# Outer chunk loops of the selective-scan block on the scalar and tensor engines

A Trainium2 kernel in raw Bass, reviewed for correctness before it was run.

## The reference

~~~python
import numpy as np
import jax
import jax.numpy as jnp
def _softmax(x, axis=-1):
    return jax.nn.softmax(x, axis=axis)
def _gelu(x):
    return jax.nn.gelu(x, approximate=True)
def _silu(x):
    return jax.nn.silu(x)
def _sigmoid(x):
    return jax.nn.sigmoid(x)
def _layernorm(x, axis=-1, eps=1e-05):
    m = jnp.mean(x, axis=axis, keepdims=True)
    v = jnp.var(x, axis=axis, keepdims=True)
    return (x - m) / jnp.sqrt(v + eps)
def _scatter_add(tgt, idx, src, axis=0):
    return tgt.at[idx].add(src)
def _segment_sum(src, seg, n):
    return jax.ops.segment_sum(src, seg, n)
kernel_name = 'mk_macaron_d1_jaxref_r8_a8f6b9'
def setup_inputs(seed: int=0):
    np.random.seed(seed)
    _w = jnp.asarray
    def _L0_attn_setup():
        import jax, jax.numpy as jnp
        import numpy as np
        B, L = (2, 512)
        D_MODEL, D_INNER, D_STATE, D_CONV, DT_RANK = (128, 256, 16, 4, 64)
        EPS = 1e-05
        key = jax.random.key(seed)
        ks = jax.random.split(key, 8)
        s = lambda k, shape, scale=0.02: jax.random.normal(k, shape, jnp.float32) * scale
        A_init = jnp.tile(jnp.arange(1, D_STATE + 1, dtype=jnp.float32), (D_INNER, 1))
        return {'x': jax.random.normal(ks[0], (B, L, D_MODEL), jnp.float32), 'W_in': s(ks[1], (D_MODEL, 2 * D_INNER)), 'conv_w': s(ks[2], (D_INNER, D_CONV), 0.2), 'conv_b': jnp.zeros((D_INNER,), jnp.float32), 'W_x': s(ks[3], (D_INNER, DT_RANK + 2 * D_STATE)), 'W_dt': s(ks[4], (DT_RANK, D_INNER), 0.1), 'b_dt': jnp.full((D_INNER,), -4.6, jnp.float32), 'A_log': jnp.log(A_init), 'D_skip': jnp.ones((D_INNER,), jnp.float32), 'W_out': s(ks[5], (D_INNER, D_MODEL)), 'ln_g': jnp.ones((D_MODEL,), jnp.float32), 'ln_b': jnp.zeros((D_MODEL,), jnp.float32)}
    _L0_attn_in = _L0_attn_setup()
    def _L0_ffn_setup():
        import jax, jax.numpy as jnp
        import numpy as np
        B, S, DIM, FFN, E = (4, 256, 128, 512, 8)
        key = jax.random.key(seed)
        k0, k1, k2, k3 = jax.random.split(key, 4)
        scale = 0.02
        return {'hidden_states': jax.random.normal(k0, (B, S, DIM), jnp.float32), 'router_w': jax.random.normal(k1, (DIM, E), jnp.float32) * scale, 'router_b': jnp.zeros((E,), jnp.float32), 'w1': jax.random.normal(k2, (E, DIM, 2 * FFN), jnp.float32) * scale, 'w2': jax.random.normal(k3, (E, FFN, DIM), jnp.float32) * scale}
    _L0_ffn_in = _L0_ffn_setup()
    _d = {'L0_attn_x': _L0_attn_in['x'], 'L0_attn_W_in': _L0_attn_in['W_in'], 'L0_attn_conv_w': _L0_attn_in['conv_w'], 'L0_attn_conv_b': _L0_attn_in['conv_b'], 'L0_attn_W_x': _L0_attn_in['W_x'], 'L0_attn_W_dt': _L0_attn_in['W_dt'], 'L0_attn_b_dt': _L0_attn_in['b_dt'], 'L0_attn_A_log': _L0_attn_in['A_log'], 'L0_attn_D_skip': _L0_attn_in['D_skip'], 'L0_attn_W_out': _L0_attn_in['W_out'], 'L0_attn_ln_g': _L0_attn_in['ln_g'], 'L0_attn_ln_b': _L0_attn_in['ln_b'], 'L0_ffn_router_w': _L0_ffn_in['router_w'], 'L0_ffn_router_b': _L0_ffn_in['router_b'], 'L0_ffn_w1': _L0_ffn_in['w1'], 'L0_ffn_w2': _L0_ffn_in['w2']}
    _x0 = _d['L0_attn_x']
    _d['L0_attn_x'] = jax.random.normal(jax.random.fold_in(jax.random.key(seed), 1), (2, 1024, 128), dtype=_x0.dtype)
    del _x0
    return _d
def reference(L0_attn_x, L0_attn_W_in, L0_attn_conv_w, L0_attn_conv_b, L0_attn_W_x, L0_attn_W_dt, L0_attn_b_dt, L0_attn_A_log, L0_attn_D_skip, L0_attn_W_out, L0_attn_ln_g, L0_attn_ln_b, L0_ffn_router_w, L0_ffn_router_b, L0_ffn_w1, L0_ffn_w2):
    def _L0_attn_ref(x, W_in, conv_w, conv_b, W_x, W_dt, b_dt, A_log, D_skip, W_out, ln_g, ln_b):
        import jax, jax.numpy as jnp
        import numpy as np
        B, L = (2, 512)
        D_MODEL, D_INNER, D_STATE, D_CONV, DT_RANK = (128, 256, 16, 4, 64)
        EPS = 1e-05
        Bsz, Lseq, _ = x.shape
        xz = x @ W_in
        xc, z = jnp.split(xz, 2, axis=-1)
        xp = jnp.pad(xc, ((0, 0), (D_CONV - 1, 0), (0, 0)))
        xc = sum((xp[:, k:k + Lseq, :] * conv_w[:, k] for k in range(D_CONV))) + conv_b
        xc = jax.nn.silu(xc)
        dbl = xc @ W_x
        dt_r = dbl[..., :DT_RANK]
        Bm = dbl[..., DT_RANK:DT_RANK + D_STATE]
        Cm = dbl[..., DT_RANK + D_STATE:]
        dt = jax.nn.softplus(dt_r @ W_dt + b_dt)
        A = -jnp.exp(A_log)
        def step(h, inps):
            x_t, dt_t, B_t, C_t = inps
            dA = jnp.exp(dt_t[..., None] * A)
            h = dA * h + (dt_t * x_t)[..., None] * B_t[:, None, :]
            y_t = jnp.einsum('bds,bs->bd', h, C_t)
            return (h, y_t)
        h0 = jnp.zeros((Bsz, D_INNER, D_STATE), x.dtype)
        xs = (xc.transpose(1, 0, 2), dt.transpose(1, 0, 2), Bm.transpose(1, 0, 2), Cm.transpose(1, 0, 2))
        _, ys = jax.lax.scan(step, h0, xs)
        y = ys.transpose(1, 0, 2) + xc * D_skip
        y = y * jax.nn.silu(z)
        out = y @ W_out
        mu = out.mean(-1, keepdims=True)
        var = out.var(-1, keepdims=True)
        return (out - mu) / jnp.sqrt(var + EPS) * ln_g + ln_b
    def _L0_ffn_ref(hidden_states, router_w, router_b, w1, w2):
        import jax, jax.numpy as jnp
        import numpy as np
        B, S, DIM, FFN, E = (4, 256, 128, 512, 8)
        b, s, d = hidden_states.shape
        x = hidden_states.reshape(-1, d)
        logits = x @ router_w + router_b
        route = jax.nn.softmax(logits, axis=1)
        max_prob = jnp.max(route, axis=1, keepdims=True)
        max_ind = jnp.argmax(route, axis=1)
        out = jnp.zeros_like(x)
        num_experts = w1.shape[0]
        for e in range(num_experts):
            h = x @ w1[e]
            a, g = jnp.split(h, 2, axis=1)
            y = jax.nn.silu(a) * g @ w2[e]
            out = jnp.where((max_ind == e)[:, None], y, out)
        out = out * max_prob
        return out.reshape(b, s, d)
    x = L0_attn_x
    x = x + 0.5 * _L0_ffn_ref(_layernorm(x, axis=-1), L0_ffn_router_w, L0_ffn_router_b, L0_ffn_w1, L0_ffn_w2)
    x = x + _L0_attn_ref(_layernorm(x, axis=-1), L0_attn_W_in, L0_attn_conv_w, L0_attn_conv_b, L0_attn_W_x, L0_attn_W_dt, L0_attn_b_dt, L0_attn_A_log, L0_attn_D_skip, L0_attn_W_out, L0_attn_ln_g, L0_attn_ln_b)
    x = x + 0.5 * _L0_ffn_ref(_layernorm(x, axis=-1), L0_ffn_router_w, L0_ffn_router_b, L0_ffn_w1, L0_ffn_w2)
    return x
_drawn_inputs = setup_inputs
def setup_inputs(seed=0):
    import zlib
    import numpy as np
    out = dict(_drawn_inputs(seed))
    spreads = {'L0_attn_conv_b': (0.0, 0.1),
     'L0_attn_b_dt': (-4.599999904632568, 0.6),
     'L0_attn_D_skip': (1.0, 0.2),
     'L0_attn_ln_g': (1.0, 0.2),
     'L0_attn_ln_b': (0.0, 0.1),
     'L0_ffn_router_b': (0.0, 0.8)}
    factors = {'L0_attn_W_x': 8.0,
     'L0_attn_W_dt': 8.0,
     'L0_attn_A_log': 8.0,
     'L0_ffn_router_w': 8.0,
     'L0_ffn_w1': 8.0,
     'L0_ffn_w2': 8.0}
    for name, (base, spread) in spreads.items():
        noise = np.random.default_rng([zlib.crc32(name.encode()), seed]).standard_normal(out[name].shape)
        drawn = base * np.exp(spread * noise) if base else spread * noise
        out[name] = jnp.asarray(drawn.astype(out[name].dtype))
    for name, factor in factors.items():
        out[name] = (out[name] * factor).astype(out[name].dtype)
    return out
~~~

## The kernel before

This version passed the check below.

Parts that the change does not touch are left out, as marked.

~~~python
from contextlib import ExitStack
from types import SimpleNamespace
import concourse.bass as bass
from concourse import mybir
ALU = mybir.AluOpType
ACT = mybir.ActivationFunctionType
AX = mybir.AxisListType
F32 = mybir.dt.float32
BF16 = mybir.dt.bfloat16
I32 = mybir.dt.int32
U32 = mybir.dt.uint32
P = 128
EPS = 1e-5
GROUP = 4
def macaron_kernel(nc, x_in, W_in, conv_w, conv_b, W_x, W_dt, b_dt, A_log, D_skip, W_out, ln_g, ln_b,
                   router_w, router_b, w1, w2, out):
    B, L, D = x_in.shape
    N = B * L
    NT = N // P
    NG = NT // GROUP
    E = router_w.shape[1]
    F = w2.shape[1]
    FC = F // P
    DI = W_out.shape[0]
    NH = DI // P
    S = A_log.shape[1]
    TAPS = conv_w.shape[1]
    R = W_dt.shape[0]
    CH = 512
    NC = N // CH
    CPB = L // CH
    SLOT_TILES = (N + E * (P - 1)) // P
    PAD = TAPS - 1
    M_LOADS = 11 + 3 * NH
    ds = bass.ds
    assert D == P and NH == 2 and E == 8 and 2 * S == 32 and SLOT_TILES % 2 == 1
    with ExitStack() as ctx:
        def sb(name, shape, dt=F32):
            return ctx.enter_context(nc.sbuf_tensor(name, shape, dt))
        def sem(name):
            return ctx.enter_context(nc.semaphore(name))
        slot_x = nc.dram_tensor("slot_x", (SLOT_TILES * P, D), F32).ap()
        slot_y = nc.dram_tensor("slot_y", (SLOT_TILES * P, D), F32).ap()
# ... lines 44 to 67 left out
        D_skip_sb = sb("D_skip_sb", [P, NH])
        D_diag = sb("D_diag", [P, NH, P])
        A_sb = sb("A_sb", [P, NH, S])
        neg_A = sb("neg_A", [P, NH * S])
# ... lines 72 to 75 left out
        xnT = sb("xnT", [P, N])
        y_tok = xnT
        stats = sb("stats", [P, NT, 6])
        mean = sb("mean", [P, NT])
# ... lines 80 to 100 left out
        tile_expert = sb("tile_expert", [1, SLOT_TILES], I32)
        phase = sb("phase", [P, NH * B * (PAD + L) + 14 * CH])
        def carve(*shapes):
            views, at = [], 0
# ... lines 105 to 118 left out
        xc_pre, dt_rank, soft_abs, soft_exp, soft_ln, soft_pos, soft_err, bc_rest = carve(
            (P, NH, B, PAD + L), (R, 2, CH), (P, 2, CH), (P, 2, CH), (P, 2, CH), (P, 2, CH), (P, 2, CH), (64, 2, CH))
        H, B_sb, dBx, hC, y_sb, yz = carve(
            (P, 2, NH, CH), (P, 2, CH), (P, 2, NH, CH), (P, 2, NH, CH), (P, NH, CH), (P, 2, NH, CH))
        xc = sb("xc", [P, NH, N])
        silu_z = sb("silu_z", [P, NH, N])
        dt = sb("dt", [P, NH, N])
        dtx = sb("dtx", [P, NH, N])
        carry = sb("carry", [P, S * NH])
        bc_parts = sb("bc_parts", [96, N + CH], BF16)
        psum = ctx.enter_context(nc.psum_tensor("psum", [P, 8, 512], F32))
        loaded_x = sem("loaded_x")
# ... lines 131 to 151 left out
        FF = [ffn_sems("ffn0"), ffn_sems("ffn1")]
        M = SimpleNamespace(**{n: sem(f"m_{n}") for n in (
# ... lines 154 to 156 left out
            "dtx_ready", "bc1_ready", "bc_rest_ready", "bc2_ready", "bc3_ready",
            "B_psum", "B_ready", "C_psum", "dA_ready", "dBx_ready", "scan_done", "hC_ready", "sum_done",
            "carry_clear", "carry_ready", "y_psum", "y_ready", "yz_ready", "o_psum", "o_ready", "pre_ready", "scale_ready", "x_ready")})
        M.norm = norm_sems("m")
        M.out_norm = norm_sems("mo")
        def norm_vector(dve, s, src):
            with dve.Fori(0, NG) as g:
                for k in range(GROUP):
                    j = g * GROUP + k
                    nc.vector.bn_stats(stats[:, ds(j, 1), :].rearrange("p a b -> p (a b)"),
                                       src[:, ds(j * D, D)]).then_inc(s.stats_done, 1)
            dve.wait_ge(s.stats_done, NT)
            mean_even, mean_odd = stats[:, :, 1], stats[:, :, 4]
# ... lines 170 to 178 left out
            dve.wait_ge(s.rstd_ready, 1)
            with dve.Fori(0, NG) as g:
                for k in range(GROUP):
                    j = g * GROUP + k
                    nc.vector.tensor_scalar(xn_tok[:, ds(j * D, D)], src[:, ds(j * D, D)], mean[:, ds(j, 1)],
                                            rstd[:, ds(j, 1)], ALU.subtract, ALU.mult).then_inc(s.xn_ready, 1)
        def chain(dve, instruction):
            dve_count[0] += 1
# ... lines 187 to 191 left out
        def norm_transposes(pe, s):
            for g in range(NG):
                pe.wait_ge(s.xn_ready, GROUP * (g + 1))
                for k in range(GROUP):
                    j = g * GROUP + k
                    nc.tensor.transpose(psum[:, g, k * P:(k + 1) * P], xn_tok[:, j * D:(j + 1) * D],
                                        ident[:]).then_inc(s.xnT_psum, 1)
        def norm_evacuate(act, s):
            for g in range(NG):
                act.wait_ge(s.xnT_psum, GROUP * (g + 1))
                nc.scalar.copy(xnT[:, g * CH:(g + 1) * CH], psum[:, g, :]).then_inc(s.xnT_ready, 1)
        def ffn_sync(sp, f):
            def load(t, k):
                sp.dma_start(xs_sb[:, k, :], slot_x[ds(t * P, P), :]).then_inc(f.xs_loaded[k], 16)
            def store(t, k):
                sp.wait_ge(f.ys_ready, t + 1)
                sp.dma_start(slot_y[ds(t * P, P), :], ys_sb[:, k, :]).then_inc(f.ys_stored[k], 16)
            def step(t, k):
                sp.wait_ge(f.xsT_psum, t)
# ... lines 211 to 214 left out
            load(1, 1)
            with sp.Fori(0, (SLOT_TILES - 3) // 2) as i:
                step(2 * i + 1, 1)
                step(2 * i + 2, 0)
# ... lines 219 to 221 left out
        def ffn_gpsimd(pool, f):
# ... lines 223 to 230 left out
            for j in range(NT):
                nc.gpsimd.indirect_dma_start(y_tok[:, j * D:(j + 1) * D], None, slot_y,
                                             bass.IndirectOffsetOnAxis(ap=slot[:, j:j + 1], axis=0)
                                             ).then_inc(f.gathered, 16)
        def ffn_vector(dve, f):
# ... lines 236 to 278 left out
            def turn(t, k):
                dve.wait_ge(f.xsT_psum, t + 1)
                if not isinstance(t, int) or t >= 2:
                    dve.wait_ge(f.h_g, t - 1)
                nc.vector.tensor_copy(xsT_sb[:, k, :], psum[:, 7, k * P:(k + 1) * P]).then_inc(f.xsT_ready, 1)
            def gate(t, k):
                dve.wait_ge(f.gate_ready, t + 1)
                dve.wait_ge(f.h_g, t + 1)
                if not isinstance(t, int) or t >= 2:
                    dve.wait_ge(f.uT_psum, t - 1)
                nc.vector.tensor_tensor(u_sb[:, k, :], gate_sb[:, k, :], psum[:, 2 * k + 1, :],
                                        ALU.mult).then_inc(f.u_ready, 1)
            def give(t, k):
                dve.wait_ge(f.ys_psum, t + 1)
                if not isinstance(t, int) or t >= 2:
                    dve.wait_ge(f.ys_stored[k], ys_store_count(t, k))
                nc.vector.tensor_copy(ys_sb[:, k, :], psum[:, 6, 0:D]).then_inc(f.ys_ready, 1)
            def ys_store_count(t, k):
                return (t - k) * 8
            def step(t, k):
                turn(t, k)
                gate(t - 1, 1 - k)
                if not isinstance(t, int) or t >= 2:
                    give(t - 2, k)
            turn(0, 0)
            step(1, 1)
            with dve.Fori(1, (SLOT_TILES - 1) // 2) as i:
                dve_pair(step, i)
            step(SLOT_TILES - 1, 0)
# ... lines 308 to 310 left out
            dve.wait_ge(f.gathered, 16 * NT)
            with dve.Fori(0, NG) as g:
                for k in range(GROUP):
                    j = g * GROUP + k
                    nc.vector.scalar_tensor_tensor(out=x_tok[:, ds(j * D, D)], in0=y_tok[:, ds(j * D, D)],
                                                   scalar=half_prob[:, ds(j, 1)], in1=x_tok[:, ds(j * D, D)],
                                                   op0=ALU.mult, op1=ALU.add).then_inc(f.combined, 1)
            dve.wait_ge(f.combined, NT)
# ... lines 319 to 321 left out
        def ffn_scalar(act, f):
            norm_evacuate(act, f.norm)
            act.wait_ge(f.sub_ready, 1)
            nc.scalar.activation(expo[:], logits[:], ACT.Exp).then_inc(f.expo_ready, 1)
            def silu(t, k):
                act.wait_ge(f.h_a, t + 1)
                if not isinstance(t, int) or t >= 2:
                    act.wait_ge(f.u_ready, t - 1)
                nc.scalar.activation(gate_sb[:, k, :], psum[:, 2 * k, :], ACT.Silu).then_inc(f.gate_ready, 1)
            def turned(t, k):
                act.wait_ge(f.uT_psum, t + 1)
                if not isinstance(t, int) or t >= 2:
                    act.wait_ge(f.ys_psum, t - 1)
                nc.scalar.copy(uT_sb[:, k, :], psum[:, 4 + k, :]).then_inc(f.uT_ready, 1)
            def step(t, k):
                silu(t, k)
# ... lines 338 to 340 left out
            step(2, 0)
            with act.Fori(1, (SLOT_TILES - 1) // 2) as i:
                step(2 * i + 1, 1)
                step(2 * i + 2, 0)
            turned(SLOT_TILES - 1, 0)
        def ffn_tensor(pe, f):
            norm_transposes(pe, f.norm)
            for j in range(NT):
                pe.wait_ge(f.norm.xnT_ready, j // GROUP + 1)
                nc.tensor.matmul(psum[:, 4, j * E:(j + 1) * E], xnT[:, j * P:(j + 1) * P], router_sb[:],
                                 start=True, stop=True).then_inc(f.logits_psum, 1)
            pe.wait_ge(f.chosen_ready, 1)
            flat = chosen[:].rearrange("p e j -> p (e j)")
            nc.tensor.matmul(psum[:, 5, 0:E * NT], earlier[:], flat, start=True, stop=True).then_inc(f.prefix_psum, 1)
            nc.tensor.matmul(psum[:, 6, 0:E * NT], ones[:], flat, start=True, stop=True).then_inc(f.prefix_psum, 1)
            pe.wait_ge(loaded_w, 16 * 2 * E)
            pe.wait_ge(f.tile_expert_ready, 1)
            def turn(t, k):
                pe.wait_ge(f.xs_loaded[k], (t - k) * 8 + 16)
                if not isinstance(t, int) or t >= 2:
                    pe.wait_ge(f.xsT_ready, t - 1)
                nc.tensor.transpose(psum[:, 7, k * P:(k + 1) * P], xs_sb[:, k, :], ident[:]).then_inc(f.xsT_psum, 1)
            def expert_of(t):
                return nc.tensor.value_load(tile_expert[0:1, ds(t, 1)], min_val=0, max_val=E - 1)
            def hidden(t, k, part, e):
                bank, done = (2 * k, f.h_a) if part == 0 else (2 * k + 1, f.h_g)
                if part == 0:
                    pe.wait_ge(f.xsT_ready, t + 1)
                if not isinstance(t, int) or t >= 2:
                    if part == 0:
                        pe.wait_ge(f.gate_ready, t - 1)
                    else:
                        pe.wait_ge(f.u_ready, t - 1)
                nc.tensor.matmul(psum[:, bank, :], xsT_sb[:, k, :], w1_sb[:, ds(e * (2 * F) + part * F, F)],
                                 start=True, stop=True).then_inc(done, 1)
            def turn_u(t, k):
                pe.wait_ge(f.u_ready, t + 1)
                if not isinstance(t, int) or t >= 2:
                    pe.wait_ge(f.uT_ready, t - 1)
                for c in range(FC):
                    last = nc.tensor.transpose(psum[:, 4 + k, c * P:(c + 1) * P], u_sb[:, k, c * P:(c + 1) * P], ident[:])
                last.then_inc(f.uT_psum, 1)
            def down(t, k, e):
                pe.wait_ge(f.uT_ready, t + 1)
                if not isinstance(t, int) or t >= 1:
                    pe.wait_ge(f.ys_ready, t)
                for c in range(FC):
                    last = nc.tensor.matmul(psum[:, 6, 0:D], uT_sb[:, k, c * P:(c + 1) * P],
                                            w2_sb[:, ds(e * (FC * D) + c * D, D)], start=(c == 0), stop=(c == FC - 1))
                last.then_inc(f.ys_psum, 1)
            def step(t, k, ahead=True):
                e, e_before = expert_of(t), expert_of(t - 1)
                hidden(t, k, 0, e)
# ... lines 394 to 404 left out
            step(2, 0)
            with pe.Fori(1, (SLOT_TILES - 3) // 2) as i:
                step(2 * i + 1, 1)
                step(2 * i + 2, 0)
            step(SLOT_TILES - 2, 1)
            step(SLOT_TILES - 1, 0, ahead=False)
            turn_u(SLOT_TILES - 1, 0)
            down(SLOT_TILES - 1, 0, expert_of(SLOT_TILES - 1))
        with nc.Block() as block:
            @block.sync
            def _(sp):
# ... lines 416 to 441 left out
            def _(pool):
# ... lines 443 to 462 left out
                for part in range(3):
                    then(nc.gpsimd.affine_select(out=pick_row[:], in_=pick_row[:], compare_op=ALU.not_equal, fill=1.0,
                                                 base=-2 * S * part, pattern=[[-1, 2 * S]], channel_multiplier=1))
                nc.gpsimd.memset(bc_parts[:, N:N + CH], 0.0)
                nc.gpsimd.sem_inc(consts_ready, 1)
                pool.wait_ge(cleared, 16)
                ffn_gpsimd(pool, FF[0])
# ... lines 470 to 476 left out
            def _(act):
                ffn_scalar(act, FF[0])
            @block.tensor
            def _(pe):
                pe.wait_ge(loaded_small, 32)
                pe.wait_ge(consts_ready, 2)
                ffn_tensor(pe, FF[0])
        with nc.Block() as block:
            @block.sync
            def _(sp):
                pass
            @block.gpsimd
            def _(pool):
                nc.gpsimd.memset(xc_pre[:, :, :, 0:PAD], 0.0).then_inc(M.pads_clear, 1)
                norm_pool(pool, M.norm)
                for n in range(NC * NH):
                    pool.wait_ge(M.soft_exp_ready, n + 1)
                    pool.wait_ge(M.round_ready, n + 1)
# ... lines 495 to 501 left out
            def _(dve):
                dve.wait_ge(loaded_m, 16 * M_LOADS)
                norm_vector(dve, M.norm, x_tok)
                for h in range(NH):
                    nc.vector.tensor_scalar(D_diag[:, h, :], ident[:], D_skip_sb[:, h:h + 1], None, ALU.mult
                                            ).then_inc(M.D_diag_ready, 1)
                dve.wait_ge(M.A_exp, 1)
                chain(dve, nc.vector.tensor_scalar(neg_A[:], A_sb[:].rearrange("p h s -> p (h s)"), -1.0, None, ALU.mult))
                dve.wait_ge(M.pads_clear, 1)
                for b in range(B):
                    dve.wait_ge(M.xc_pre_ready, NH * CPB * (b + 1))
                    for tap in range(TAPS):
                        for h in range(NH):
                            shifted = xc_pre[:, h, b, tap:tap + L]
                            acc = xc[:, h, b * L:(b + 1) * L]
                            w = conv_w_sb[:, h, tap:tap + 1]
                            if tap == 0:
# ... lines 519 to 523 left out
                            step.then_inc(M.conv_step, 1)
                for c in range(NC):
                    k = c % 2
                    dve.wait_ge(M.bc1_ready, c + 1)
                    if c >= 2:
                        dve.wait_ge(M.bc2_ready, c - 1)
                    cols = slice(c * CH, (c + 1) * CH)
                    bank = psum[0:64, 4 * k + 1, :]
                    nc.vector.tensor_tensor(bc_rest[:, k, :], bank, bc_parts[0:64, cols], ALU.subtract
                                            ).then_inc(M.bc_rest_ready, 1)
                    for h in range(NH):
# ... lines 535 to 540 left out
                    dve.wait_ge(M.bc2_ready, c + 1)
                    nc.vector.tensor_tensor(bc_parts[0:32, cols], bc_rest[0:32, k, :], bc_parts[0:32, cols],
                                            ALU.subtract).then_inc(M.bc3_ready, 1)
                    for h in range(NH):
                        n = c * NH + h
                        dve.wait_ge(M.lnerr_ready, n + 1)
                        dve.wait_ge(M.soft_pos_ready, n + 1)
                        nc.vector.tensor_tensor(dt[:, h, cols], soft_ln[:, h, :], soft_pos[:, h, :], ALU.add
                                                ).then_inc(M.dt_ready, 1)
                        dve.wait_ge(M.dt_ready, n + 1)
                        nc.vector.tensor_tensor(dtx[:, h, cols], dt[:, h, cols], xc[:, h, cols], ALU.mult
                                                ).then_inc(M.dtx_ready, 1)
            @block.scalar
            def _(act):
                act.wait_ge(loaded_m, 16 * M_LOADS)
                nc.scalar.activation(A_sb[:], A_sb[:], ACT.Exp).then_inc(M.A_exp, 1)
                norm_evacuate(act, M.norm)
                for c in range(NC):
                    b, q = divmod(c, CPB)
                    for h in range(NH):
                        act.wait_ge(M.xcz_psum, 2 * NH * c + h + 1)
                        nc.scalar.copy(xc_pre[:, h, b, PAD + q * CH:PAD + (q + 1) * CH],
                                       psum[:, 4 * (c % 2) + h, :]).then_inc(M.xc_pre_ready, 1)
                    for h in range(NH):
                        act.wait_ge(M.xcz_psum, 2 * NH * c + NH + h + 1)
                        nc.scalar.activation(silu_z[:, h, c * CH:(c + 1) * CH], psum[:, 4 * (c % 2) + NH + h, :],
                                             ACT.Silu).then_inc(M.silu_z_ready, 1)
                for b in range(B):
                    for h in range(NH):
                        act.wait_ge(M.conv_step, NH * (TAPS * b + TAPS - 1) + h + 1)
                        nc.scalar.activation(xc[:, h, b * L:(b + 1) * L], xc[:, h, b * L:(b + 1) * L], ACT.Silu,
                                             bias=conv_b_sb[:, h:h + 1]).then_inc(M.xc_ready, 1)
                nc.scalar.preload_act_table_set("natural_log_exp_and_others")
                for c in range(NC):
                    k = c % 2
                    cols = slice(c * CH, (c + 1) * CH)
                    act.wait_ge(M.proj_psum, 2 * c + 1)
                    if c >= 2:
                        act.wait_ge(M.v_psum, NH * (c - 1))
                    nc.scalar.copy(dt_rank[:, k, :], psum[0:R, 4 * k, :]).then_inc(M.dtr_ready, 1)
                    act.wait_ge(M.proj_psum, 2 * c + 2)
                    nc.scalar.copy(bc_parts[:, cols], psum[0:96, 4 * k + 1, :]).then_inc(M.bc1_ready, 1)
                    for h in range(NH):
                        n = c * NH + h
# ... lines 585 to 593 left out
                        act.wait_ge(M.soft_abs_ready, n + 1)
                        nc.scalar.activation(soft_exp[:, h, :], soft_abs[:, h, :], ACT.Exp, scale=-1.0
                                             ).then_inc(M.soft_exp_ready, 1)
                        act.wait_ge(M.soft_exp_ready, n + 1)
                        nc.scalar.activation(soft_ln[:, h, :], soft_exp[:, h, :], ACT.Ln, bias=1.0
                                             ).then_inc(M.soft_ln_ready, 1)
                    act.wait_ge(M.bc_rest_ready, c + 1)
                    nc.scalar.copy(bc_parts[0:64, cols], bc_rest[:, k, :]).then_inc(M.bc2_ready, 1)
            @block.tensor
            def _(pe):
                pe.wait_ge(loaded_m, 16 * M_LOADS)
                norm_transposes(pe, M.norm)
                for c in range(NC):
                    pe.wait_ge(M.norm.xnT_ready, max(c + 1, NG if 4 * (c % 2) == 0 else 0))
                    if c >= 2:
                        pe.wait_ge(M.silu_z_ready, NH * (c - 1))
                        pe.wait_ge(M.xc_pre_ready, NH * (c - 1))
                    for m in range(2 * NH):
                        nc.tensor.matmul(psum[:, 4 * (c % 2) + m, :], W_in_sb[:, m * P:(m + 1) * P],
                                         xnT[:, c * CH:(c + 1) * CH], start=True, stop=True).then_inc(M.xcz_psum, 1)
                def project(c):
                    pe.wait_ge(M.xc_ready, NH * (c // CPB + 1))
                    pe.wait_ge(M.silu_z_ready, NH * NC)
                    if c >= 2:
                        pe.wait_ge(M.dtr_ready, c - 1)
                        pe.wait_ge(M.bc_rest_ready, c - 1)
                    for m, w, rows in ((0, W_dtr_sb, R), (1, W_bc_sb, 96)):
                        for h in range(NH):
                            lhsT = w[:, h, :] if m == 0 else w[:, h, :, :].rearrange("p a b -> p (a b)")
                            mm = nc.tensor.matmul(psum[0:rows, 4 * (c % 2) + m, :], lhsT,
                                                  xc[:, h, c * CH:(c + 1) * CH], start=(h == 0), stop=(h == NH - 1))
                        mm.then_inc(M.proj_psum, 1)
                def delta(c):
# ... lines 627 to 629 left out
                    for h in range(NH):
                        nc.tensor.matmul(psum[:, 4 * (c % 2) + 2 + h, :], W_dt_sb[:, h * P:(h + 1) * P],
                                         dt_rank[:, c % 2, :], start=True, stop=True).then_inc(M.v_psum, 1)
                project(0)
                for c in range(1, NC):
                    project(c)
                    delta(c - 1)
                delta(NC - 1)
        with ExitStack() as core:
            dA_bank = [psum[:, h, :] for h in range(NH)]
            C_bank = [psum[:, 2 + k, :] for k in range(2)]
            B_bank = psum[:, 4, :]
            y_bank = [psum[:, 5 + h, :] for h in range(NH)]
            o_bank = psum[:, 7, :]
            STEPS = NC * S
            block = core.enter_context(nc.Block())
# ... lines 646 to 649 left out
            def _(pool):
                def step(k, c, parity):
                    pool.wait_ge(M.B_ready, k + 1)
                    pool.wait_ge(M.scan_done, 2 * k + 2)
                    nc.gpsimd.tensor_tensor(dBx[:, parity, :, :], dtx[:, :, c * CH:(c + 1) * CH],
                                            B_sb[:, parity:parity + 1, :].broadcast_to([P, NH, CH]),
                                            ALU.mult).then_inc(M.dBx_ready, 1)
                for c in range(NC):
                    with pool.Fori(0, S // 2) as i:
                        for parity in range(2):
                            step(c * S + 2 * i + parity, c, parity)
                norm_pool(pool, M.out_norm)
            @block.vector
            def _(dve):
                nc.vector.sem_inc(M.scan_done, 4)
                nc.vector.sem_inc(M.hC_ready, 2)
                def step(k, s, parity):
                    dve.wait_ge(M.dBx_ready, k + 1)
                    dve.wait_ge(M.carry_ready, k + 1)
                    dve.wait_ge(M.hC_ready, k + 1)
                    for h in range(NH):
                        dve.wait_ge(M.dA_ready, 2 * k + h + 1)
                        nc.vector.tensor_tensor_scan(H[:, parity, h, :], dA_bank[h], dBx[:, parity, h, :],
                                                     carry[:, ds(s * NH + h, 1)],
                                                     ALU.mult, ALU.add).then_inc(M.scan_done, 1)
                    dve.wait_ge(M.C_psum, k + 1)
                    dve.wait_ge(M.sum_done, k + 1)
                    dve.wait_ge(M.scan_done, 2 * k + 6)
                    nc.vector.tensor_tensor(hC[:, parity, :, :], H[:, parity, :, :],
                                            C_bank[parity].unsqueeze(1).broadcast_to([P, NH, CH]),
                                            ALU.mult).then_inc(M.hC_ready, 1)
                def gate(c, parity):
                    dve.wait_ge(M.y_ready, c + 1)
                    if c >= 2:
                        dve.wait_ge(M.o_psum, (c - 1) * GROUP)
                    nc.vector.tensor_tensor(yz[:, parity, :, :], y_sb[:], silu_z[:, :, c * CH:(c + 1) * CH],
                                            ALU.mult).then_inc(M.yz_ready, 1)
                for c in range(NC):
                    if c % CPB == 0:
                        dve.wait_ge(M.carry_ready, c * S + 2)
                        nc.vector.memset(carry[:], 0.0).then_inc(M.carry_clear, 1)
                        dve.wait_ge(M.carry_clear, c // CPB + 1)
                    with dve.Fori(0, S // 2) as i:
                        for parity in range(2):
                            step(c * S + 2 * i + parity, 2 * i + parity, parity)
                    gate(c, c % 2)
                for g in range(NG):
                    rows = slice(g * GROUP * D, (g + 1) * GROUP * D)
                    nc.vector.tensor_tensor(x_tok[:, rows].rearrange("p (j d) -> p j d", d=D),
                                            x_tok[:, rows].rearrange("p (j d) -> p j d", d=D),
                                            ln_b_sb[:].unsqueeze(1).broadcast_to([P, GROUP, D]),
                                            ALU.add).then_inc(M.pre_ready, 1)
                dve.wait_ge(M.o_ready, NC)
                norm_vector(dve, M.out_norm, y_tok)
                for g in range(NG):
                    rows = slice(g * GROUP * D, (g + 1) * GROUP * D)
                    dve.wait_ge(M.out_norm.xn_ready, GROUP * (g + 1))
                    nc.vector.tensor_tensor(xn_tok[:, rows].rearrange("p (j d) -> p j d", d=D),
                                            xn_tok[:, rows].rearrange("p (j d) -> p j d", d=D),
                                            ln_g_sb[:].unsqueeze(1).broadcast_to([P, GROUP, D]),
                                            ALU.mult).then_inc(M.scale_ready, 1)
                for g in range(NG):
                    rows = slice(g * GROUP * D, (g + 1) * GROUP * D)
                    dve.wait_ge(M.scale_ready, g + 1)
                    dve.wait_ge(M.pre_ready, g + 1)
                    nc.vector.tensor_tensor(x_tok[:, rows], x_tok[:, rows], xn_tok[:, rows],
                                            ALU.add).then_inc(M.x_ready, 1)
                dve.wait_ge(M.x_ready, NG)
            @block.scalar
            def _(act):
                def spread(k, parity):
                    act.wait_ge(M.B_psum, k + 1)
                    if not isinstance(k, int):
                        act.wait_ge(M.dBx_ready, k - 1)
                    nc.scalar.copy(B_sb[:, parity, :], B_bank).then_inc(M.B_ready, 1)
                def decay(k, c, s):
                    for h in range(NH):
                        act.wait_ge(M.scan_done, 2 * k + 3 + h)
                        nc.scalar.activation(dA_bank[h], dt[:, h, ds(c * CH, CH)], ACT.Exp,
                                             scale=neg_A[:, ds(s + h * S, 1)]).then_inc(M.dA_ready, 1)
                def keep(k, s, parity):
                    act.wait_ge(M.scan_done, 2 * k + 6)
                    nc.scalar.copy(carry[:, ds(s * NH, NH)], H[:, parity, :, CH - 1]).then_inc(M.carry_ready, 1)
                def leave(c):
                    act.wait_ge(M.y_psum, c + 1)
                    if not isinstance(c, int) or c >= 1:
                        act.wait_ge(M.yz_ready, c)
                    nc.scalar.copy(y_sb[:], psum[:, 5:5 + NH, :]).then_inc(M.y_ready, 1)
                def project(c):
                    act.wait_ge(M.o_psum, (c + 1) * GROUP)
                    nc.scalar.copy(y_tok[:, ds(c * (GROUP * D), GROUP * D)], o_bank).then_inc(M.o_ready, 1)
                nc.scalar.sem_inc(M.carry_ready, 2)
                spread(0, 0)
                spread(1, 1)
                with act.Fori(0, NC) as c:
                    with act.Fori(0, S // 2) as i:
                        for parity in range(2):
                            k = c * S + 2 * i + parity
                            decay(k, c, 2 * i + parity)
                            spread(k + 2, parity)
                            keep(k, 2 * i + parity, parity)
                    leave(c)
                    project(c)
            @block.tensor
            def _(pe):
                def spread(bank, row, c, done):
                    nc.tensor.matmul(bank, pick_row[:, ds(row, 1)].broadcast_to([96, P]),
                                     bc_parts[:, ds(c * CH, CH)], start=True, stop=True).then_inc(done, 1)
                def skip(c):
                    pe.wait_ge(M.y_ready, c)
                    for h in range(NH):
                        nc.tensor.matmul(y_bank[h], D_diag[:, h, :], xc[:, h, ds(c * CH, CH)], start=True, stop=False)
                def step(k, parity, C_next, B_next, last=False):
                    pe.wait_ge(M.hC_ready, k + 3)
                    spread(C_bank[parity], S + C_next[1], C_next[0], M.C_psum)
                    pe.wait_ge(M.B_ready, k + 3)
                    spread(B_bank, B_next[1], B_next[0], M.B_psum)
                    for h in range(NH):
                        mm = nc.tensor.matmul(y_bank[h], ident[:], hC[:, parity, h, :], start=False, stop=last)
                    mm.then_inc(M.sum_done, 1)
                    return mm
                def project(c, parity):
                    pe.wait_ge(M.yz_ready, c + 1)
                    pe.wait_ge(M.o_ready, c)
                    for t in range(GROUP):
                        for h in range(NH):
                            mm = nc.tensor.matmul(o_bank[:, t * D:(t + 1) * D], yz[:, parity, h, t * P:(t + 1) * P],
                                                  W_out_sb[:, h, :], start=(h == 0), stop=(h == NH - 1))
                        mm.then_inc(M.o_psum, 1)
                nc.tensor.sem_inc(M.sum_done, 2)
                spread(B_bank, 0, 0, M.B_psum)
                spread(C_bank[0], S, 0, M.C_psum)
                spread(C_bank[1], S + 1, 0, M.C_psum)
                for n in (1, 2):
                    pe.wait_ge(M.B_ready, n)
                    spread(B_bank, n, 0, M.B_psum)
                with pe.Fori(0, NC // 2) as pair:
                    for parity_c in range(2):
                        c = pair * 2 + parity_c
                        skip(c)
                        AHEAD = 4
                        with pe.Fori(0, (S - AHEAD) // 2) as i:
                            for parity in range(2):
                                s = 2 * i + parity
                                step(c * S + s, parity, (c, s + 2), (c, s + 3))
                        for s in range(S - AHEAD, S):
                            step(c * S + s, s % 2, (c + (s + 2) // S, (s + 2) % S), (c + (s + 3) // S, (s + 3) % S),
                                 last=(s == S - 1))
                        pe.wait_ge(M.sum_done, c * S + S + 2)
                        pe.sem_inc(M.y_psum, 1)
                        project(c, parity_c)
        with nc.Block() as block:
            @block.sync
            def _(sp):
                ffn_sync(sp, FF[1])
                sp.wait_ge(FF[1].combined, NT)
                sp.dma_start(out.rearrange("b (j p) d -> p (b j) d", p=P),
                             x_tok[:].rearrange("p (j d) -> p j d", d=D)).then_inc(out_stored, 16)
                sp.wait_ge(out_stored, 16)
            @block.gpsimd
            def _(pool):
                ffn_gpsimd(pool, FF[1])
            @block.vector
            def _(dve):
                ffn_vector(dve, FF[1])
            @block.scalar
            def _(act):
                ffn_scalar(act, FF[1])
            @block.tensor
            def _(pe):
                ffn_tensor(pe, FF[1])
_NAMES = ["attn_x", "attn_W_in", "attn_conv_w", "attn_conv_b", "attn_W_x", "attn_W_dt", "attn_b_dt", "attn_A_log",
          "attn_D_skip", "attn_W_out", "attn_ln_g", "attn_ln_b", "ffn_router_w", "ffn_router_b", "ffn_w1", "ffn_w2"]
def kernel(**inputs):
    import numpy as np
    import concourse.bacc as bacc
    from concourse.bass_utils import run_bass_kernel_spmd
    nc = bacc.Bacc("TRN2", target_bir_lowering=False, num_devices=1)
    arrays, args = {}, []
    for name in _NAMES:
        a = np.ascontiguousarray(inputs["L0_" + name])
        arrays[name] = a
        args.append(nc.dram_tensor(name, a.shape, mybir.dt.from_np(a.dtype), kind="ExternalInput").ap())
    shape = inputs["L0_attn_x"].shape
    args.append(nc.dram_tensor("out", shape, F32, kind="ExternalOutput").ap())
    macaron_kernel(nc, *args)
    r = run_bass_kernel_spmd(nc, [arrays], core_ids=[0])
    return r.results[0]["out"]
~~~

## The change

The scan block walks four 512-column chunks, each with sixteen state steps. The vector and GpSimd programs already unroll the chunk loop in Python and keep a hardware loop only over the states. This version gives the scalar and tensor programs the same form, so chunk offsets become constant slices and the per-chunk semaphore targets become immediates. Register arithmetic and outer back-edges go away, and the waits that would ask for zero on the first chunk are dropped.

~~~diff
--- before.py
+++ after.py
@@ -724,25 +724,25 @@
                     nc.scalar.copy(B_sb[:, parity, :], B_bank).then_inc(M.B_ready, 1)
                 def decay(k, c, s):
                     for h in range(NH):
                         act.wait_ge(M.scan_done, 2 * k + 3 + h)
-                        nc.scalar.activation(dA_bank[h], dt[:, h, ds(c * CH, CH)], ACT.Exp,
+                        nc.scalar.activation(dA_bank[h], dt[:, h, c * CH:(c + 1) * CH], ACT.Exp,
                                              scale=neg_A[:, ds(s + h * S, 1)]).then_inc(M.dA_ready, 1)
                 def keep(k, s, parity):
                     act.wait_ge(M.scan_done, 2 * k + 6)
                     nc.scalar.copy(carry[:, ds(s * NH, NH)], H[:, parity, :, CH - 1]).then_inc(M.carry_ready, 1)
                 def leave(c):
                     act.wait_ge(M.y_psum, c + 1)
-                    if not isinstance(c, int) or c >= 1:
+                    if c >= 1:
                         act.wait_ge(M.yz_ready, c)
                     nc.scalar.copy(y_sb[:], psum[:, 5:5 + NH, :]).then_inc(M.y_ready, 1)
                 def project(c):
                     act.wait_ge(M.o_psum, (c + 1) * GROUP)
-                    nc.scalar.copy(y_tok[:, ds(c * (GROUP * D), GROUP * D)], o_bank).then_inc(M.o_ready, 1)
+                    nc.scalar.copy(y_tok[:, c * GROUP * D:(c + 1) * GROUP * D], o_bank).then_inc(M.o_ready, 1)
                 nc.scalar.sem_inc(M.carry_ready, 2)
                 spread(0, 0)
                 spread(1, 1)
-                with act.Fori(0, NC) as c:
+                for c in range(NC):
                     with act.Fori(0, S // 2) as i:
                         for parity in range(2):
                             k = c * S + 2 * i + parity
                             decay(k, c, 2 * i + parity)
@@ -753,13 +753,14 @@
             @block.tensor
             def _(pe):
                 def spread(bank, row, c, done):
                     nc.tensor.matmul(bank, pick_row[:, ds(row, 1)].broadcast_to([96, P]),
-                                     bc_parts[:, ds(c * CH, CH)], start=True, stop=True).then_inc(done, 1)
+                                     bc_parts[:, c * CH:(c + 1) * CH], start=True, stop=True).then_inc(done, 1)
                 def skip(c):
-                    pe.wait_ge(M.y_ready, c)
-                    for h in range(NH):
-                        nc.tensor.matmul(y_bank[h], D_diag[:, h, :], xc[:, h, ds(c * CH, CH)], start=True, stop=False)
+                    if c >= 1:
+                        pe.wait_ge(M.y_ready, c)
+                    for h in range(NH):
+                        nc.tensor.matmul(y_bank[h], D_diag[:, h, :], xc[:, h, c * CH:(c + 1) * CH], start=True, stop=False)
                 def step(k, parity, C_next, B_next, last=False):
                     pe.wait_ge(M.hC_ready, k + 3)
                     spread(C_bank[parity], S + C_next[1], C_next[0], M.C_psum)
                     pe.wait_ge(M.B_ready, k + 3)
@@ -769,9 +770,10 @@
                     mm.then_inc(M.sum_done, 1)
                     return mm
                 def project(c, parity):
                     pe.wait_ge(M.yz_ready, c + 1)
-                    pe.wait_ge(M.o_ready, c)
+                    if c >= 1:
+                        pe.wait_ge(M.o_ready, c)
                     for t in range(GROUP):
                         for h in range(NH):
                             mm = nc.tensor.matmul(o_bank[:, t * D:(t + 1) * D], yz[:, parity, h, t * P:(t + 1) * P],
                                                   W_out_sb[:, h, :], start=(h == 0), stop=(h == NH - 1))
@@ -782,23 +784,21 @@
                 spread(C_bank[1], S + 1, 0, M.C_psum)
                 for n in (1, 2):
                     pe.wait_ge(M.B_ready, n)
                     spread(B_bank, n, 0, M.B_psum)
-                with pe.Fori(0, NC // 2) as pair:
-                    for parity_c in range(2):
-                        c = pair * 2 + parity_c
-                        skip(c)
-                        AHEAD = 4
-                        with pe.Fori(0, (S - AHEAD) // 2) as i:
-                            for parity in range(2):
-                                s = 2 * i + parity
-                                step(c * S + s, parity, (c, s + 2), (c, s + 3))
-                        for s in range(S - AHEAD, S):
-                            step(c * S + s, s % 2, (c + (s + 2) // S, (s + 2) % S), (c + (s + 3) // S, (s + 3) % S),
-                                 last=(s == S - 1))
-                        pe.wait_ge(M.sum_done, c * S + S + 2)
-                        pe.sem_inc(M.y_psum, 1)
-                        project(c, parity_c)
+                AHEAD = 4
+                for c in range(NC):
+                    skip(c)
+                    with pe.Fori(0, (S - AHEAD) // 2) as i:
+                        for parity in range(2):
+                            s = 2 * i + parity
+                            step(c * S + s, parity, (c, s + 2), (c, s + 3))
+                    for s in range(S - AHEAD, S):
+                        step(c * S + s, s % 2, (c + (s + 2) // S, (s + 2) % S), (c + (s + 3) // S, (s + 3) % S),
+                             last=(s == S - 1))
+                    pe.wait_ge(M.sum_done, (c + 1) * S + 2)
+                    pe.sem_inc(M.y_psum, 1)
+                    project(c, c % 2)
         with nc.Block() as block:
             @block.sync
             def _(sp):
                 ffn_sync(sp, FF[1])
~~~

## The check

The check is the build for the chip, then a run in the instruction-level simulator with its race detector on. The run must end, and the outputs must be finite and agree with the reference within bounds. The ways it can end:

A. it passes
B. a data race: two accesses to the same memory (SBUF, PSUM or DRAM) that nothing orders, a PSUM bank conflict among them
C. a semaphore race: a wait that different increments can meet, or an increment or clear that is not ordered with a wait and can change what the wait sees
D. deadlock or hang: instructions wait on each other for ever, whether the build finds the cycle, the simulator stops, or the run times out
E. NaN or inf turns up in an output or on the way
F. wrong values: finite, but they differ from the reference by more than the check allows
G. a read of memory that was never written or still holds another tile's data, or an access out of bounds
H. the build refuses the kernel: no space, an operand or instruction that the hardware rules do not allow, or a check of the builder such as low-precision accumulation
I. the chip stops the program with an error

## The review, before the run

Sizes: N = 2048, CH = 512, NC = 4, S = 16, NH = 2, CPB = 2. The question is whether any instruction, address or semaphore target differs from the passing version.

**Dropped waits.** `skip(0)` no longer waits on `y_ready`, PE `project(0)` no longer waits on `o_ready`, and `leave(0)` skips `yz_ready`. Each target was 0, which orders nothing. Banks 5, 6 and 7 have no earlier user in this block, and the previous block has ended. For c >= 1 the targets are unchanged.

**y banks 5 and 6.** PE writes them in `skip(c)` with `start=True`, then accumulates 16 steps. `pe.wait_ge(M.sum_done, (c + 1) * S + 2)` equals the old `c * S + S + 2`. The initial `sem_inc(M.sum_done, 2)` plus 16(c+1) step increments reaches exactly that. `y_psum` then releases `leave(c)`. `skip(c+1)` waits for `y_ready` c+1, so the scalar read is over before the bank is cleared. `last=(s == S - 1)` still falls only in the static tail.

**o bank 7.** PE `project(c)` gives four `o_psum` increments. The scalar engine waits for `(c + 1) * GROUP`, and PE waits for `o_ready` c before writing the bank again. Safe.

**y_sb and yz.** `leave(c)` waits for `yz_ready` c, so gate c-1 has read `y_sb`. `yz` has two slots. Gate c waits for `o_psum` (c-1)*4, which closes the use of that slot two chunks earlier. The tensor side's `c % 2` matches the vector side's `gate(c, c % 2)`.

**B path.** PE issues 3 spreads ahead plus 64, so `B_psum` reaches 67. The scalar engine needs at most k+3 = 66 at k = 63. PE step k waits for `B_ready` k+3, which `spread(k + 2, parity)` supplies in scalar step k.
- The type test `if not isinstance(k, int)` in scalar `spread` is the place where a Python c could have removed a needed wait. k is `c * S + 2 * i + parity` with i still a hardware loop value, so k+2 is not an int and the `dBx_ready` wait stays.
- Only the two prologue calls skip that wait, as before.

**C banks 2 and 3.** Step k overwrites `C_bank[parity]` after `hC_ready` k+3. With the initial 2, that is the multiply of step k itself. Static tail calls s = 12..15 use `s % 2`, and c*16 is even, so parity agrees with the vector side.

**dA banks and carry.** `scan_done` starts at 4. Decay (k,h) waits for 2k+3+h, which is scan (k-1,h). `keep(k)` waits for 2k+6, both scans of step k. The memset at c = 2 waits for `carry_ready` 34, which is `keep(31)`. These lines are untouched and k takes the same 64 values.

**Bounds.** The largest tensor-side chunk is `c + (s + 3) // S` = 4, giving `bc_parts[:, 2048:2560]`. The tensor is N + CH = 2560 wide and `memset(bc_parts[:, N:N + CH], 0.0)` initialises the tail. `dt`, `xc` and `y_tok` slices end at 2048. `pick_row` columns stay below 32.

**Loop form.** PE covers 6 trips of 2 plus 4 static steps, 16 per chunk. The scalar engine covers 8 trips of 2. An int plus a loop expression, as in `c * S + 2 * i + parity`, is already built by the vector and GpSimd code with Python c, including c = 0. Four consecutive `Fori` loops on one engine are used there too, and nesting depth falls. Indentation keeps `leave(c)` and `project(c)` outside the inner loop.

**Deadlock.** Per-engine order is identical: vector gate c needs `y_ready` from `leave(c)`, PE `project(c)` needs `yz_ready`, scalar `project(c)` needs `o_psum`. No cycle is added.

**Build and numerics.** Consecutive immediate waits before one instruction already occur in the projection block. Operand shapes, dtypes, start/stop flags and arithmetic are the same, and Exp and Copy use is unchanged.

**Least trusted place.** The scalar-side type test on k, together with the static-wait lowering around the four inner loops. Both check out above.

Chances: A 0.94, B 0.015, C 0.01, D 0.01, E 0.003, F 0.007, G 0.003, H 0.01, I 0.002.

Forecast: A.

## The result

The version passed the check.

## Which parts matter

Each of these was run through the same check:

- the change without its part at lines 740 to 740 (from `nc.scalar.copy(y_tok[:, ds(c * (GROUP * D), GROUP * D)], o_bank).then_`) of the kernel before: passed the check
- the change without its part at lines 757 to 761 (from `bc_parts[:, ds(c * CH, CH)], start=True, stop=True).then_inc(done, 1)`) of the kernel before: passed the check
- the change without its part at lines 773 to 800 (from `pe.wait_ge(M.o_ready, c)`) of the kernel before: was refused by the build ("ValueError: Cannot take boolean of RuntimeValue at compile time! Try & or | instead /   line 836, in kernel: macaron_kernel(nc, *args) /   line 753, in macaron_kernel: @block.tensor")

## Why

The passing result fits the count: the change alters how offsets and semaphore targets are written, and not the values that the scalar and tensor engines use. The chunk index runs over 0 to 3 in both forms, and every 512-column slice and chunk target comes out the same. Only waits whose target was 0 have gone.

**Guards and loop form belong together.** The new `skip` tests `if c >= 1:` and the new loop is `for c in range(NC):`. With the part at lines 773 to 800 left out, the old `with pe.Fori(0, NC // 2) as pair:` returns and c becomes a loop value. The build then refuses: "Cannot take boolean of RuntimeValue at compile time!". In that variant `skip` holds the only `c >= 1` test left in the tensor program, and it is the first thing each chunk calls. That it is the failing line is an inference, since the part of the message shown names the `@block.tensor` line and no line inside the tensor program. The scalar `leave` has the same test and needs the same Python loop; reverting that loop alone was not run.

**The dropped zero wait.** With the part at lines 757 to 761 left out, `pe.wait_ge(M.y_ready, c)` is issued with 0 on chunk 0 and `ds(c * CH, CH)` takes a Python integer; it passed. So for `skip` neither the wait on 0 nor its removal matters, and `ds` and the plain slice both work. Leaving out line 740 shows the same for the `y_tok` destination.

**y banks.** The tensor engine waits with `pe.wait_ge(M.sum_done, (c + 1) * S + 2)` before `pe.sem_inc(M.y_psum, 1)`. The semaphore starts at 2 and gains 16 per chunk, so the targets 18, 34, 50 and 66 are met only by the last step of each chunk. Writing `c * S + 2` there could release the scalar copy while the last step's matmuls are still in flight (not run). `skip(c + 1)` clears the banks only after `y_ready` c + 1. `project(c)` has by then also waited for `yz_ready` c + 1, which the vector gate raises only after the same `y_ready`.

**o bank and yz.** `project(c)` waits for `o_ready` c from chunk 1 on, so the scalar copy of the previous chunk is over. `project(c, c % 2)` reads the slot that `gate(c, c % 2)` wrote. A fixed 0 there would read the wrong slot on odd chunks and give wrong values (not run).

**B_sb.** In the scalar `spread`, `if not isinstance(k, int):` keeps the wait on `dBx_ready`. Since k still contains the inner loop value i, k + 2 is no Python integer and the wait stays. Had the inner loop become a Python range too, that wait would vanish, leaving `B_sb` open to being overwritten while GpSimd reads it (not run).

**Bounds.** The largest look-ahead chunk is `c + (s + 3) // S` = 4, columns 2048 to 2559 of `bc_parts`. The tensor is N + CH = 2560 wide and `nc.gpsimd.memset(bc_parts[:, N:N + CH], 0.0)` fills the end.

The evidence does not settle whether the new form is faster. It also holds no separate run of the scalar loop, the `leave` guard or the `decay` slice.

## On a chip

No run on a chip is shown. The Trainium skill's page "PSUM — Partial Sum Buffer" says that two engines on one bank and quadrant at the same time raise an error without being arbitrated, and that an increment on a sequencer instruction does not signal completion, so `pe.sem_inc(M.y_psum, 1)` must stay behind its `sum_done` wait, as the code has it. Whether fewer outer back-edges save time on this kernel rests on nothing shown.

## The review in hindsight

The forecast of A was right. The deciding step was to recompute each wait target for a Python c and find only targets of 0 removed, with 18 to 66 on `sum_done` unchanged. The check that k in the scalar `spread` is still not an int was also the right one, because that type test is where a Python c could have silently removed a needed wait.

One coupling went unstated. The review lists the dropped waits but does not say that `if c >= 1:` can be built only because the enclosing loop became `for c in range(NC):`. The build's refusal of the run without lines 773 to 800 fits this pairing. It did not affect the forecast, since the change converts both loops.

## What to carry to other kernels

When a hardware loop becomes a Python loop, recompute every semaphore target and slice with the integer index, and confirm that only waits for 0 disappear. A Python test such as `if c >= 1:` needs a Python index: here the build refused the tensor program when its outer `Fori` came back while such a guard stayed. Also read every type test on an index that mixes both kinds of loop, and establish whether the result is still a runtime value.
